# Message phase: slot codes stored once in DRAM as bytes and broadcast back per group, so one-hot pick matrices are built directly on VectorE

A Trainium2 kernel in raw Bass, reviewed for correctness before it was run.

## The reference

~~~python
import numpy as np
import jax
import jax.numpy as jnp
def _softmax(x, axis=-1):
    return jax.nn.softmax(x, axis=axis)
def _gelu(x):
    return jax.nn.gelu(x, approximate=True)
def _silu(x):
    return jax.nn.silu(x)
def _sigmoid(x):
    return jax.nn.sigmoid(x)
def _layernorm(x, axis=-1, eps=1e-05):
    m = jnp.mean(x, axis=axis, keepdims=True)
    v = jnp.var(x, axis=axis, keepdims=True)
    return (x - m) / jnp.sqrt(v + eps)
def _scatter_add(tgt, idx, src, axis=0):
    return tgt.at[idx].add(src)
def _segment_sum(src, seg, n):
    return jax.ops.segment_sum(src, seg, n)
kernel_name = 'mk_gnn_resnorm_d2_gnn_r32_40d893'
def setup_inputs(seed: int=0):
    np.random.seed(seed)
    _w = jnp.asarray
    def _rec_inputs():
        import jax
        import jax.numpy as jnp
        _gk = jax.random.key(seed)
        x = -0.0003713 + 1 * jax.random.normal(jax.random.fold_in(_gk, 1), (3125, 128), jnp.float32)
        src = jax.random.randint(jax.random.fold_in(_gk, 2), (100000,), 0, 3125, jnp.int32)
        dst = jnp.minimum((3125 * jax.random.uniform(jax.random.fold_in(_gk, 3), (100000,)) ** 2.0).astype(jnp.int32), 99999)
        _o = jnp.argsort(dst, stable=True)
        src = src[_o]
        dst = dst[_o]
        edge_attr_64 = -5.16925e-05 + 1.00005 * jax.random.normal(jax.random.fold_in(_gk, 11), (100000, 64), jnp.float32)
        edge_type_8 = jax.random.randint(jax.random.fold_in(_gk, 13), (100000,), 0, 8, jnp.int32)
        return (x, src, dst, edge_attr_64, edge_type_8)
    x, src, dst, edge_attr_64, edge_type_8 = _rec_inputs()
    def _L0_gnn_setup():
        import jax, jax.numpy as jnp
        import numpy as np
        N_NODES = 3125
        N_EDGES = 50000
        IN_CH = 128
        OUT_CH = 128
        EDGE_DIM = 64
        key = jax.random.key(seed)
        ks = jax.random.split(key, 7)
        x = jax.random.normal(ks[0], (N_NODES, IN_CH), dtype=jnp.float32)
        edge_index = jax.random.randint(ks[1], (2, N_EDGES), 0, N_NODES, dtype=jnp.int64)
        edge_attr = jax.random.normal(ks[2], (N_EDGES, EDGE_DIM), dtype=jnp.float32)
        lim1 = 1.0 / np.sqrt(IN_CH)
        W_lin = jax.random.uniform(ks[3], (IN_CH, OUT_CH), minval=-lim1, maxval=lim1, dtype=jnp.float32)
        b_lin = jax.random.uniform(ks[4], (OUT_CH,), minval=-lim1, maxval=lim1, dtype=jnp.float32)
        lim2 = 1.0 / np.sqrt(EDGE_DIM)
        W_edge = jax.random.uniform(ks[5], (EDGE_DIM, OUT_CH), minval=-lim2, maxval=lim2, dtype=jnp.float32)
        b_edge = jax.random.uniform(ks[6], (OUT_CH,), minval=-lim2, maxval=lim2, dtype=jnp.float32)
        return {'x': x, 'edge_index': edge_index, 'edge_attr': edge_attr, 'W_lin': W_lin, 'b_lin': b_lin, 'W_edge': W_edge, 'b_edge': b_edge}
    _L0_gnn_all = _L0_gnn_setup()
    _L0_gnn_in = {k: v for k, v in _L0_gnn_all.items() if k in ('W_lin', 'b_lin', 'W_edge', 'b_edge')}
    del _L0_gnn_all
    def _L1_gnn_setup():
        import jax, jax.numpy as jnp
        import numpy as np
        N = 3125
        E = 18750
        R = 8
        F = 128
        H = 128
        def rgcn_conv(x, src, dst, etype, W, root, bias):
            n, r = (x.shape[0], W.shape[0])
            msg = x[src]
            seg = dst * r + etype
            sums = jax.ops.segment_sum(msg, seg, num_segments=n * r)
            cnt = jax.ops.segment_sum(jnp.ones((src.shape[0],), dtype=x.dtype), seg, num_segments=n * r)
            h = (sums / jnp.maximum(cnt, 1.0)[:, None]).reshape(n, r, -1)
            return jnp.einsum('nrf,rfo->no', h, W) + x @ root + bias
        key = jax.random.key(seed)
        ks = jax.random.split(key, 12)
        s = 0.05
        x = jax.random.normal(ks[0], (N, F), dtype=jnp.float32)
        edge_index = jax.random.randint(ks[1], (2, E), 0, N, dtype=jnp.int64)
        edge_type = jnp.sort(jax.random.randint(ks[2], (E,), 0, R, dtype=jnp.int64))
        return {'x': x, 'edge_index': edge_index, 'edge_type': edge_type, 'W1': jax.random.normal(ks[3], (R, F, H), dtype=jnp.float32) * s, 'root1': jax.random.normal(ks[4], (F, H), dtype=jnp.float32) * s, 'b1': jax.random.normal(ks[5], (H,), dtype=jnp.float32) * s, 'W2': jax.random.normal(ks[6], (R, H, H), dtype=jnp.float32) * s, 'root2': jax.random.normal(ks[7], (H, H), dtype=jnp.float32) * s, 'b2': jax.random.normal(ks[8], (H,), dtype=jnp.float32) * s, 'W3': jax.random.normal(ks[9], (R, H, H), dtype=jnp.float32) * s, 'root3': jax.random.normal(ks[10], (H, H), dtype=jnp.float32) * s, 'b3': jax.random.normal(ks[11], (H,), dtype=jnp.float32) * s}
    _L1_gnn_all = _L1_gnn_setup()
    _L1_gnn_in = {k: v for k, v in _L1_gnn_all.items() if k in ('W1', 'root1', 'b1', 'W2', 'root2', 'b2', 'W3', 'root3', 'b3')}
    del _L1_gnn_all
    return {'x': x, 'src': src, 'dst': dst, 'edge_attr_64': edge_attr_64, 'edge_type_8': edge_type_8, 'L0_gnn_W_lin': _L0_gnn_in['W_lin'], 'L0_gnn_b_lin': _L0_gnn_in['b_lin'], 'L0_gnn_W_edge': _L0_gnn_in['W_edge'], 'L0_gnn_b_edge': _L0_gnn_in['b_edge'], 'L1_gnn_W1': _L1_gnn_in['W1'], 'L1_gnn_root1': _L1_gnn_in['root1'], 'L1_gnn_b1': _L1_gnn_in['b1'], 'L1_gnn_W2': _L1_gnn_in['W2'], 'L1_gnn_root2': _L1_gnn_in['root2'], 'L1_gnn_b2': _L1_gnn_in['b2'], 'L1_gnn_W3': _L1_gnn_in['W3'], 'L1_gnn_root3': _L1_gnn_in['root3'], 'L1_gnn_b3': _L1_gnn_in['b3']}
def reference(x, src, dst, edge_attr_64, edge_type_8, L0_gnn_W_lin, L0_gnn_b_lin, L0_gnn_W_edge, L0_gnn_b_edge, L1_gnn_W1, L1_gnn_root1, L1_gnn_b1, L1_gnn_W2, L1_gnn_root2, L1_gnn_b2, L1_gnn_W3, L1_gnn_root3, L1_gnn_b3):
    import jax
    import jax.numpy as jnp
    def _L0_gnn_ref(x, edge_index, edge_attr, W_lin, b_lin, W_edge, b_edge):
        import jax, jax.numpy as jnp
        import numpy as np
        N_NODES = 3125
        N_EDGES = 50000
        IN_CH = 128
        OUT_CH = 128
        EDGE_DIM = 64
        h = x @ W_lin + b_lin
        row, col = (edge_index[0], edge_index[1])
        x_j = h[col]
        msg = x_j + (edge_attr @ W_edge + b_edge)
        aggr = jax.ops.segment_sum(msg, row, num_segments=h.shape[0])
        return jax.nn.relu(aggr)
    def _L1_gnn_ref(x, edge_index, edge_type, W1, root1, b1, W2, root2, b2, W3, root3, b3):
        import jax, jax.numpy as jnp
        import numpy as np
        N = 3125
        E = 18750
        R = 8
        F = 128
        H = 128
        def rgcn_conv(x, src, dst, etype, W, root, bias):
            n, r = (x.shape[0], W.shape[0])
            msg = x[src]
            seg = dst * r + etype
            sums = jax.ops.segment_sum(msg, seg, num_segments=n * r)
            cnt = jax.ops.segment_sum(jnp.ones((src.shape[0],), dtype=x.dtype), seg, num_segments=n * r)
            h = (sums / jnp.maximum(cnt, 1.0)[:, None]).reshape(n, r, -1)
            return jnp.einsum('nrf,rfo->no', h, W) + x @ root + bias
        src, dst = (edge_index[0], edge_index[1])
        u = jax.nn.relu(rgcn_conv(x, src, dst, edge_type, W1, root1, b1))
        u = jax.nn.relu(rgcn_conv(u, src, dst, edge_type, W2, root2, b2))
        return rgcn_conv(u, src, dst, edge_type, W3, root3, b3)
    edge_index = jnp.stack([src, dst])
    x = _layernorm(x + _L0_gnn_ref(x, edge_index, edge_attr_64, L0_gnn_W_lin, L0_gnn_b_lin, L0_gnn_W_edge, L0_gnn_b_edge), axis=-1)
    x = _layernorm(x + _L1_gnn_ref(x, edge_index, edge_type_8, L1_gnn_W1, L1_gnn_root1, L1_gnn_b1, L1_gnn_W2, L1_gnn_root2, L1_gnn_b2, L1_gnn_W3, L1_gnn_root3, L1_gnn_b3), axis=-1)
    return x
_drawn_inputs = setup_inputs
def setup_inputs(seed=0):
    import zlib
    import numpy as np
    out = dict(_drawn_inputs(seed))
    spreads = {}
    factors = {}
    for name, (base, spread) in spreads.items():
        noise = np.random.default_rng([zlib.crc32(name.encode()), seed]).standard_normal(out[name].shape)
        drawn = base * np.exp(spread * noise) if base else spread * noise
        out[name] = jnp.asarray(drawn.astype(out[name].dtype))
    for name, factor in factors.items():
        out[name] = (out[name] * factor).astype(out[name].dtype)
    return out
~~~

## The kernel before

This version passed the check below.

Parts that the change does not touch are left out, as marked.

~~~python
from contextlib import ExitStack
import concourse.bass as bass
from concourse import mybir
F32 = mybir.dt.float32
F16 = mybir.dt.float16
BF16 = mybir.dt.bfloat16
I32 = mybir.dt.int32
ALU = mybir.AluOpType
ACT = mybir.ActivationFunctionType
AX = mybir.AxisListType
ET = mybir.EngineType
P = 128
D = 128
EA = 64
R = 8
EPS = 1e-5
CH = 8
CLAMPED = "a count of window starts at or before the tile, less one, cannot leave 0..NW-1"
BUCKET = "a count of bucket starts at or before the tile, less one, cannot leave 0..NW*R-1"
def ds(start, size):
    return bass.ds(start, size)
def gnn_resnorm(nc, x, src, dst, edge_attr, edge_type, W_lin, b_lin, W_edge, b_edge, W1, root1, b1,
                W2, root2, b2, W3, root3, b3, out):
    N = x.shape[0]
    E = src.shape[0]
    NW = -(-N // P)
    LAST = N - (NW - 1) * P
    COLS = -(-E // (P * CH * 2)) * CH * 2
    FULL = E - (P - 1) * COLS
    EC = COLS // CH
    TC = -(-(E // P + NW) // CH)
    TILES = TC * CH
    HT = TILES // 2
    HC = COLS // 2
    SLOTS = TILES * P
    EA1 = EA + 1
    SUM = D + EA1
    META = 3
    ZB = 8
    SPARE = TILES - (E + P - 1) // P
    PAY = EA + META
    FREE = 4095
    FREE_WIN = FREE >> 7
    CB = 11
    NB = 4
# ... lines 46 to 49 left out
    BLK = 4
    Q = NW * R // 2
    F = 2 * NW
    CELLS = Q * F
    PADDED = E + CELLS * (BLK - 1)
    SUPER = P * BLK
    NS = (PADDED + NW * (SUPER - BLK)) // SUPER
    NS = -(-NS // 10) * 10
    HI = NS * BLK
    TA = (PADDED + NW * R * (P - BLK)) // P
    TA = -(-TA // BLK) * BLK
    AG = TA // BLK
    TA3 = TA // 3
    SLOTS_A = TA * P
    JB = P // BLK
    KEYBITS = 13
    SORT_AT = 9400
    LOWEST = 71
    NOKEY = (1 << KEYBITS) - 1
    GC = 16
    GROUPS = COLS // GC
    GB = GC // 4
    F1 = F + 1
    LEAD = 18
    BUILDS = (EC - LEAD) // 2
    SPG = NS // (TC // NB)
    SPH = SPG // 2
    RB = 6
    assert Q == 100 and F == 50 and CELLS <= NOKEY and HI <= 1024 and TA % 3 == 0 and TA3 <= 512 and AG % 4 == 1
    assert COLS % GC == 0 and GROUPS % 2 == 1 and LEAD % 2 == 0 and EC % 2 == 0 and BUILDS % 2 == 0 and BUILDS < GROUPS
    assert NS == SPG * (TC // NB) and SPG % 4 == 2 and TA < 2048 and NS <= 512 and SPH * BLK * R * 3 <= 512
    ctx = ExitStack()
    with ctx:
        def sb(name, shape, dt=F32):
            return ctx.enter_context(nc.sbuf_tensor(name, shape, dt))
        def sem(name):
            return ctx.enter_context(nc.semaphore(name))
        slot_rows = nc.dram_tensor("slot_rows", [SLOTS + NW * P + COLS, PAY], F32).ap()
        slot_blocks = slot_rows.rearrange("(b r) f -> b (r f)", r=P // ZB)
        msgs = nc.dram_tensor("msgs", [SLOTS_A, D], F32).ap()
        msg_blocks = msgs.rearrange("(b k) f -> b (k f)", k=BLK)
        msg_groups = msgs.rearrange("(g i p) f -> g p i f", p=P, i=BLK)
        slot_chunks = slot_rows[0:SLOTS, :].rearrange("(i k p) f -> i p k f", p=P, k=CH)
        def words(tensor, start, size, dt=F32):
            return tensor[:, start:start + size] if dt == F32 else tensor[:, start:start + size].bitcast(dt)
        iota_h = sb("iota_h", [P, TA], F16)
        iota = sb("iota", [P, P])
        iota1 = sb("iota1", [P, P])
        ones = sb("ones", [P, P])
        ones_h = sb("ones_h", [P, P], F16)
        before = sb("before", [P, P])
        ident = sb("ident", [P, P])
        ident_h = sb("ident_h", [P, P], F16)
        half_h = sb("half_h", [P, P], F16)
        zeros = sb("zeros", [P, P // ZB * PAY])
        eps = sb("eps", [P, 1])
        not_same = sb("not_same", [P, 1])
        iota1_h = sb("iota1_h", [P, P], F16)
        part = sb("part", [P, 1])
        part_i = sb("part_i", [P, 1], I32)
        neg_lo = zeros[:, 0:NS]
        neg_w = zeros[:, NS:2 * NS]
        square = zeros[:, 2 * NS:2 * NS + 2 * P].rearrange("p (b m) -> p b m", b=2)
        block_of = sb("block_of", [P, JB, BLK], F16)
# ... lines 114 to 145 left out
        HALF = NW * COLS // 2
# ... lines 147 to 175 left out
        CS = CH * (D + PAY)
# ... lines 177 to 211 left out
        MID = 18816
        mid = sb("mid", [P, MID])
        at = 0
        def take(size, dt=F32):
            nonlocal at
            at += size
# ... lines 218 to 264 left out
        sums = take(NW * SUM)
        h = sums[:, 0:NW * D]
        nodes = take(NW * D)
        kept_hT = take(NW * P)
        w_rel = take(3 * (R + 1) * D).rearrange("p (l f) -> p l f", l=3)
        late = at
        a_sel = take(2 * BLK * P, F16).rearrange("p (b k m) -> p b k m", b=4, k=BLK)
        a_pick = take(2 * BLK * P).rearrange("p (b m) -> p b m", b=2)
        a_out = take(4 * BLK * D).rearrange("p (b f) -> p b f", b=4)
        at = late
        rows = take(RB * BLK * D).rearrange("p (b f) -> p b f", b=RB)
        b_sel = take(2 * BLK * P).rearrange("p (b k m) -> p b k m", b=2, k=BLK)
        at = MID - TILES
        assert at >= max(late, sort_end)
        tile_win = take(TILES, I32)[0:1, :]
        ps = ctx.enter_context(nc.psum_tensor("ps", [P, 8, 512], F32))
        ps_flat = ps[:, :, :].rearrange("p a b -> p (a b)")
        ACC = -(-NW * D // 512)
        DVE_BANKS = ACC // 2 + 1
        QT = ps[0:Q, 4, 0:256].bitcast(F16)
        BITS_T = ps[0:KEYBITS, 4, 256:512].bitcast(F16)
        LOOKED = [ps[:, 5 + 2 * par, 0:4 * F1].rearrange("p (c f) -> p c f", f=F1) for par in range(2)]
        TRN = [ps[:, 2 + par, 0:256].bitcast(F16) for par in range(2)]
        LOOK = ps[:, 4, 0:SPH * BLK * R * 3]
        A_TRN = [ps[:, par, 0:256].bitcast(F16) for par in range(2)]
        assert ACC == 7 and 2 * SUM <= 512 and CH == 8 and BLK == 4 and 4 * F1 <= 512
        names = ("tails_set iota_made zeros_made pool_const src_in dst_in type_in x_in w_in spare_cleared "
                 "to_clear_made last_cleared dve_step mask_made scan_made behind_made half_made rows_made "
                 "counts_ready offsets_ready term_made term_added start_turned started_made windows_made "
                 "meta_made staged bits_made hist_picked hist_used counted "
                 "rows_summed sums_made tiles_made starts_made cells_made edge_made a_started a_counted b_started "
                 "b_counted cell_picked cell_added diff_made prefix_made table_set masks_made "
                 "qf_picked d_picked turned_q bits_copied q_copied paired same_made looked_up "
                 "column_counted table_copied mult_made columns_used lo_picked hi_picked perm_used "
                 "sort_done slots_made slots_used idx_made "
                 "sel_made pair_made tile_added s_picked s_turned s_copied s_used s_looked s_taken b_weighted w_step "
                 "a_coded pos_step bias_made nodes_cleared chunk_begun n_staged n_turned n_copied n_made "
                 "n_taken n_stat bn_step stat_begun sd_made rstd_made h_made h_made_act h_turned h_copied "
                 "y_made y_taken_act y_taken_dve a_picked a_turned a_copied a_made a_taken_dve a_taken_act "
                 "b_picked b_squared b_picked_act b_used neg_made out_made out_in")
        S = {n: sem(n) for n in names.split()}
        ea_in_sem = [sem(f"ea_loaded{i}") for i in range(2)]
        scattered = [sem(f"scattered{i}") for i in range(NB)]
        slots_in = [sem(f"slots_in{i}") for i in range(NB)]
        gathered = [[sem(f"gathered{i}_{half}") for half in range(2)] for i in range(NB)]
        stored = [sem(f"stored{i}") for i in range(4)]
        b_gathered = [sem(f"b_gathered{i}") for i in range(RB)]
        sums_of = ps[0:Q, 5, :]
        bucket_of = tile_bucket[0:1, :, :].rearrange("p q t -> p (q t)")
        NCONST = 12
        block = ctx.enter_context(nc.Block())
        def stored_before(l, b):
            return 16 * l * -(-(AG - b) // 4)
        def b_gathered_before(l, b):
            return 16 * l * -(-(NS - b) // RB)
        def taken_before(l, par):
            return l * -(-(AG - par) // 2)
        def column(picks, c):
            return picks[:, c // 2, :, c % 2]
        def wait_used(eng, semaphore, value):
            if not (isinstance(value, int) and value <= 0):
                eng.wait_ge(semaphore, value)
        def in_turns(eng, n, body, turns=2):
            for i in range(turns):
                body(i, i, 0)
# ... lines 330 to 334 left out
        def staggered(eng, n, stages):
# ... lines 336 to 348 left out
            for s in range(end, last):
                step(s)
        def in_turns_ahead(eng, n, early, late, turns=2):
            early(0, 0, 0)
            for i in range(turns):
# ... lines 354 to 359 left out
            late(n - 1, 0, n // turns)
        def in_turns_led(eng, n, early, late, turns, lead):
            end = (n - lead) // turns
            for i in range(lead):
# ... lines 364 to 371 left out
            for i in range(end * turns, n):
                if i + lead < n:
                    early(i + lead, (i + lead) % turns, (i + lead) // turns)
                late(i, i % turns, i // turns)
        def over_groups(body, eng, first, ranges, last):
            for g in range(first):
                body(g, g % 2, g // 2, g)
# ... lines 379 to 391 left out
        def _(sp):
            def edges(k, v, done):
                for p0, p1, n in ((0, 112, COLS), (112, 127, COLS), (127, 128, FULL)):
                    sp.dma_start(raw[p0:p1, k, 0:n],
                                 v[p0 * COLS:(p1 - 1) * COLS + n].rearrange("(p c) -> p c", c=n)
                                 ).then_inc(done, 16)
            sp.wait_ge(S["tails_set"], 1)
            edges(0, src, S["src_in"])
# ... lines 400 to 421 left out
            def load_x():
                sp.wait_ge(S["nodes_cleared"], 1)
                sp.dma_start(nodes[:, 0:(NW - 1) * D].rearrange("p (w f) -> p w f", f=D),
                             x[0:(NW - 1) * P, :].rearrange("(w p) f -> p w f", p=P)).then_inc(S["x_in"], 16)
# ... lines 426 to 439 left out
            def load_slots(i, b, n):
                sp.wait_ge(S["slots_used"], i + 1)
                sp.dma_start(slots[b][:, :, D:D + PAY],
                             slot_chunks[ds(i, 1), :, :, :].squeeze(0)
                             ).then_inc(slots_in[b], 16)
                if isinstance(i, int) and i == NB - 1:
                    load_x()
                    load_weights()
            in_turns(sp, TC, load_slots, NB)
            for l in range(3):
                def store_msgs(g, b, n):
                    par = b % 2
                    done = S["a_taken_act"] if par else S["a_taken_dve"]
                    sp.wait_ge(done, taken_before(l, par) + (2 * n + b // 2 + 1))
                    sp.dma_start(msg_groups[ds(g, 1), :, :, :].squeeze(0),
                                 a_out[:, b, :].rearrange("p (i f) -> p i f", f=D)).then_inc(stored[b], 16)
                in_turns(sp, AG, store_msgs, 4)
            for w in range(0, NW - 1, 8):
                sp.wait_ge(S["out_made"], w + 8)
                sp.dma_start(out[w * P:(w + 8) * P, :].rearrange("(w p) f -> p w f", p=P),
                             h[:, w * D:(w + 8) * D].rearrange("p (w f) -> p w f", f=D)).then_inc(S["out_in"], 16)
            sp.wait_ge(S["out_made"], NW)
            sp.dma_start(out[(NW - 1) * P:N, :], h[0:LAST, (NW - 1) * D:NW * D]).then_inc(S["out_in"], 16)
            sp.wait_ge(S["out_in"], 16 * (NW // 8 + 1))
        @block.gpsimd
        def _(pool):
# ... lines 466 to 514 left out
            for l in range(3):
                for b in range(4):
                    pool.wait_ge(stored[b], stored_before(l + 1, b))
                for s in range(NS):
                    wait_used(pool, S["b_used"], l * NS + s - RB + 1 if l or s >= RB else 0)
# ... lines 520 to 524 left out
        def _(act):
            act.sem_inc(S["staged"], 6)
            act.sem_inc(S["y_taken_act"], 2)
            def copy(o, i, func=ACT.Copy, **kw):
                return nc.scalar.activation(o, i, func, **kw)
            def build_rows(i, par, loaded, b, n):
# ... lines 531 to 539 left out
                if isinstance(i, int) and i == 0:
                    act.wait_ge(S["rows_made"], 1)
                copy(row_st[:, b, :], row_of[:, ds(i * CH, CH)]).then_inc(S["staged"], 1)
            act.wait_ge(S["pool_const"], NCONST)
            copy(half_h[:, :], ident[:, :], scale=0.5).then_inc(S["half_made"], 1)
            for i in range(LEAD):
                build_rows(i, i % 2, i // 2, i % NB, i // NB)
            def copy_table(c, q):
                act.wait_ge(S["column_counted"], c + 1)
                copy(table[:, q % 2, :], ps[0:Q, 2, 0:F]).then_inc(S["table_copied"], 1)
            def copy_bits(n, q):
                act.wait_ge(S["turned_q"], n + 1)
                copy(bitsT, BITS_T).then_inc(S["bits_copied"], 1)
            def copy_q(n, q):
                copy(pick_qT[:, q, :], QT).then_inc(S["q_copied"], 1)
            def copy_same(n, q):
                act.wait_ge(S["paired"], n + 1)
                copy(same[:, q, :], ps[:, 6, :], ACT.Relu, bias=not_same[:, 0:1]).then_inc(S["same_made"], 1)
            def rank_group(g, par, pair, g0):
                if g0 < BUILDS:
# ... lines 560 to 579 left out
            def make_idx(i, b, n):
                act.wait_ge(slots_in[b], 16 * n + 16)
                copy(idx_st[:, b, :], slots[b][:, :, D + EA + 2]).then_inc(S["idx_made"], 1)
            def copy_turned(i, b, n):
                for s, par, _, _ in steps_of(i, b, n):
                    act.wait_ge(S["s_turned"], s + 1)
                    wait_used(act, S["s_looked"], s - 1)
                    copy(sel_sT[:, par, :], TRN[par]).then_inc(S["s_copied"], 1)
            in_turns_ahead(act, TC, make_idx, copy_turned, NB)
            act.wait_ge(S["tile_added"], TILES + CH)
            def stage_sums(w, b, n):
                act.wait_ge(S["n_turned"], w + 1)
                copy(win_st[:, b % 2, :], sums[:, ds(w * SUM, SUM)]).then_inc(S["n_staged"], 1)
            def copy_turned_sums(w, b, n):
                par = b % 2
                act.wait_ge(S["n_turned"], w + 3)
                act.wait_ge(S["n_made"], w + 1)
                copy(hT[:, par, :], ps[:, 6, 0:P])
                copy(hT[0:EA1, 2 + par, :], ps[0:EA1, 6, P:2 * P]).then_inc(S["n_copied"], 1)
            def root_of_window_var(w, b, n):
                act.wait_ge(S["bn_step"], w + 1)
# ... lines 601 to 603 left out
            for l in range(3):
                for w in range(NW + 1):
                    if w < NW:
                        act.wait_ge(S["h_turned"], l * NW + w + 1)
                        copy(kept_hT[:, w * P:(w + 1) * P], ps[:, w % 2, 0:P], ACT.Relu if l else ACT.Copy
                             ).then_inc(S["h_copied"], 1)
                    if w:
                        act.wait_ge(S["y_made"], l * NW + w)
                        copy(y_of[:, 0:R // 2, w - 1, :], ps[:, 2 + 2 * ((w - 1) % 2), :].rearrange(
                            "p (r f) -> p r f", f=D)).then_inc(S["y_taken_act"], 1)
                def copy_pick(g, b, n):
                    par = b % 2
                    act.wait_ge(S["a_turned"], g + (l * AG + 1))
                    wait_used(act, S["a_made"], g + (l * AG - 1))
                    copy(a_pick[:, par, :], A_TRN[par]).then_inc(S["a_copied"], 1)
                def take_odd(g, b, n):
                    if b % 2:
                        act.wait_ge(S["a_made"], g + (l * AG + 1))
                        wait_used(act, stored[b], 16 * n + stored_before(l, b))
                        copy(a_out[:, b, :], ps[:, 2 + b, :]).then_inc(S["a_taken_act"], 1)
                in_turns_ahead(act, AG, copy_pick, take_odd, 4)
                if l == 0:
                    act.wait_ge(S["neg_made"], 1)
                for b in range(4):
                    act.wait_ge(stored[b], stored_before(l + 1, b))
                def square_of(s, b, n):
                    wait_used(act, S["b_picked_act"], s + (l * NS - 1))
                    copy(square[:, b % 2, :], iota[:, :], ACT.Square, bias=neg_lo[:, ds(s, 1)]
                         ).then_inc(S["b_squared"], 1)
                def pick_last(s, b, n):
# ... lines 634 to 638 left out
                if l < 2:
                    act.wait_ge(S["b_used"], NS * (l + 1))
                    for b in range(DVE_BANKS, ACC):
                        n = min(512, NW * D - 512 * b)
                        copy(h[:, 512 * b:512 * b + n], ps[:, b, 0:n]).then_inc(S["h_made_act"], 1)
            act.wait_ge(S["bn_step"], NW * 2)
            nc.scalar.activation(rstd[:, :], mv[:, :].rearrange("p (w t) -> p w t", t=2)[:, :, 1],
                                 ACT.Sqrt, bias=eps[:, 0:1]).then_inc(S["sd_made"], 1)
        @block.tensor
        def _(pe):
# ... lines 649 to 658 left out
            def add(o, a, b):
                return nc.tensor.matmul(o, a, b, start=False, stop=False, skip_group_check=True)
            def whole(o, a, b):
                return nc.tensor.matmul(o, a, b, start=True, stop=True, skip_group_check=True)
            def values(table, at, size, limit, why):
# ... lines 664 to 671 left out
            whole(ps[:, 5, 0:NW], before[:, :], counts[:, :])
            whole(ps[:, 5, 256:256 + NW], ones[:, :], counts[:, :]).then_inc(S["offsets_ready"], 1)
            pe.wait_ge(S["behind_made"], 1)
            for q in range(2):
# ... lines 676 to 685 left out
            in_turns(pe, NW, add_terms)
            nc.tensor.transpose(ps[0:NW, 5, 0:P], start_tile[:, :], ident[:, :]).then_inc(S["start_turned"], 1)
            pe.wait_ge(S["started_made"], 1)
            for q in range(2):
# ... lines 690 to 702 left out
            whole(sums_of[:, 64:64 + F], m_rhb, nblk)
            whole(sums_of[:, 128:128 + F], m_rh, nblk).then_inc(S["sums_made"], 1)
            pe.wait_ge(S["tiles_made"], 1)
            whole(sums_of[:, 200:201], m_ew, tw)
            whole(sums_of[:, 201:202], m_rl, tac[:, F - 1:F]).then_inc(S["starts_made"], 1)
            pe.wait_ge(S["cells_made"], 1)
            whole(sums_of[:, 210:211], m_sh, comb[:, F - 1:F])
            nc.tensor.transpose(ps[0:F, 5, 256:256 + Q], ta_start, ident[0:Q, 0:Q]).then_inc(S["edge_made"], 1)
            nc.tensor.matmul(ps[0:Q, 2, 0:F], ident[0:Q, 0:Q], tab0, start=True, stop=False, skip_group_check=True
                             ).then_inc(S["column_counted"], 1)
# ... lines 713 to 718 left out
            pe.wait_ge(S["b_started"], 1)
            whole(ps[:, 4, 0:NS], ones[0:Q, :], started_b).then_inc(S["b_counted"], 1)
            for f in range(F):
                pe.wait_ge(S["cell_picked"], f + 1)
                add(ps[:, 6, 0:NS], pick_j[:, f % 2, :], pick_s[:, f % 2, :]).then_inc(S["cell_added"], 1)
            pe.wait_ge(S["diff_made"], 1)
            whole(ps[:, 5, 0:NS], upto, diff)
            whole(ps[:, 5, 256:256 + NS], ones[:, :], diff).then_inc(S["prefix_made"], 1)
            pe.wait_ge(S["table_set"], 1)
            clear((0, 1))
# ... lines 729 to 823 left out
            def general(i, b, n):
                steps = steps_of(i, b, n)
                pe.wait_ge(S["sel_made"], i + 1)
                for half in range(2):
# ... lines 828 to 836 left out
                        pe.wait_ge(S["pair_made"], i * (CH // 2) + CH // 2)
                        pe.sem_inc(S["slots_used"], 1)
                    for at in steps[1:] if half else steps[:1]:
                        step(*at)
            in_turns(pe, TC, general, NB)
            look_back(NS - 1, (NS - 1) % 2, SPG - 1, TC // NB - 1)
            pe.wait_ge(S["bias_made"], 1)
            pe.wait_ge(S["w_in"], 16 * 13)
            def turn_sums(w, b, n):
                pe.wait_ge(S["n_staged"], w + 1)
                nc.tensor.transpose(ps[:, 6, 0:P], win_st[:, b % 2, 0:D], ident[:, :])
                nc.tensor.transpose(ps[0:EA1, 6, P:2 * P], win_st[:, b % 2, D:SUM], ident[:, :]
                                    ).then_inc(S["n_turned"], 1)
            def node_sums(w, b, n):
                pe.wait_ge(S["n_copied"], w + 1)
                wait_used(pe, S["n_taken"], w)
                nc.tensor.matmul(ps[:, 7, 0:D], hT[:, b % 2, :], w_lin[:, :], start=True, stop=False)
                nc.tensor.matmul(ps[:, 7, 0:D], hT[0:EA1, 2 + b % 2, :], w_ea[:, :], start=False,
                                 stop=True).then_inc(S["n_made"], 1)
            pe.wait_ge(S["a_coded"], 1)
            staggered(pe, NW, ((turn_sums, 0), (node_sums, 0)))
            for l in range(3):
                if l:
                    pe.wait_ge(S["h_made_act"], (ACC - DVE_BANKS) * l)
                for w in range(NW + 1):
                    if w < NW:
                        pe.wait_ge(S["h_made"], w + 1 if l == 0 else NW + DVE_BANKS * l)
                        wait_used(pe, S["h_copied"], l * NW + w - 1)
                        nc.tensor.transpose(ps[:, w % 2, 0:P], (h if l else nodes)[:, w * D:(w + 1) * D], ident[:, :]
                                            ).then_inc(S["h_turned"], 1)
                    if w:
                        pe.wait_ge(S["h_copied"], l * NW + w)
                        pe.wait_ge(S["y_taken_act"], l * NW + w)
                        pe.wait_ge(S["y_taken_dve"], l * NW + w)
                        for q in range(2):
                            m = whole(ps[:, 2 + 2 * ((w - 1) % 2) + q, :], kept_hT[:, (w - 1) * P:w * P],
                                      w_rel[:, l, 512 * q:512 * (q + 1)])
                        m.then_inc(S["y_made"], 1)
                pe.wait_ge(S["y_taken_act"], NW * (l + 1) + 2)
                pe.wait_ge(S["y_taken_dve"], NW * (l + 1) + 2)
                def turn_picks(g, b, n):
                    par = b % 2
                    pe.wait_ge(S["a_picked"], g + (l * AG + 1))
                    wait_used(pe, S["a_copied"], g + (l * AG - 1))
                    for k in range(BLK):
                        t = nc.tensor.transpose(A_TRN[par][:, P * k:P * (k + 1)], a_sel[:, b, k, :], ident_h[:, :])
                    t.then_inc(S["a_turned"], 1)
                def make_msgs(g, b, n):
                    par = b % 2
                    at = values(bucket_of, g * BLK, BLK, NW * R - 1, BUCKET)
                    pe.wait_ge(S["a_copied"], g + (l * AG + 1))
                    wait_used(pe, S["a_taken_act"] if par else S["a_taken_dve"],
                              2 * n + (b // 2 + taken_before(l, par) - 1))
                    for k in range(BLK):
                        m = whole(ps[:, 2 + b, P * k:P * (k + 1)], a_pick[:, par, P * k:P * (k + 1)],
                                  y_sb[:, ds(at[k] * D, D)])
                    m.then_inc(S["a_made"], 1)
                in_turns_ahead(pe, AG, turn_picks, make_msgs, 4)
                pe.wait_ge(S["a_taken_act"], taken_before(l + 1, 1))
                pe.wait_ge(S["a_taken_dve"], taken_before(l + 1, 0))
                for w in range(NW):
                    nc.tensor.matmul(ps_flat[:, w * D:(w + 1) * D], kept_hT[:, w * P:(w + 1) * P],
                                     w_rel[:, l, R * D:(R + 1) * D], start=w % 4 == 0, stop=False,
                                     skip_group_check=True)
                for bank in range(ACC):
                    n = min(512, NW * D - 512 * bank)
                    add(ps[:, bank, 0:n], ones[0:1, :], bias[l][:, :].unsqueeze(1).to_broadcast([1, n // D, D]))
                def relational(s, b, n):
                    w, = values(super_win, s, 1, NW - 1, CLAMPED)
# ... lines 906 to 913 left out
        def _(dve):
# ... lines 915 to 938 left out
            def rank(between):
                bits(key[:, :], raw[:, 0, :], 7, ALU.arith_shift_right)
                then(v.tensor_copy(win_h[:, :], key[:, :]))
                def mask(w):
                    v.tensor_scalar(in_win[:, ds(w * COLS, COLS)], win_h[:, :], iota_w[:, ds(w, 1)], None,
                                    ALU.is_equal).then_inc(S["mask_made"], 1)
                def scan(w):
                    at = ds(w * COLS, COLS)
# ... lines 947 to 1020 left out
            def in_pairs(values):
                return values.rearrange("p (c t) -> p c t", t=2)
            def pick_qf(g, par, done):
                pick_of(pick_q[par], in_pairs(q_h[:, ds(g * GC, GC)]), Q)
                pick_of(pick_f[par][:, :, 0:F, :], in_pairs(f_h[:, ds(g * GC, GC)]), F).then_inc(S[done], 1)
            def pick_hist(g, par, n):
                dve.wait_ge(S["hist_used"], g + 1)
# ... lines 1028 to 1060 left out
            then(v.scalar_tensor_tensor(m_winb, iota[0:Q, 0:Q], pq, m_win, ALU.is_gt, ALU.mult))
            then(v.tensor_scalar(m_rh, col_lo[0:Q, :], lo, None, ALU.is_equal))
            then(v.scalar_tensor_tensor(m_rhb, iota[0:Q, 0:Q], pq, m_rh, ALU.is_gt, ALU.mult))
            then(v.tensor_scalar(m_ew, col_hi[0:Q, :], hi, part_lo0[0:Q, 0:1], ALU.is_gt, ALU.mult))
            then(v.tensor_scalar(m_rl, col_lo[0:Q, :], pq, None, ALU.is_gt))
            then(v.tensor_scalar(m_sh, iota[0:Q, 0:Q], part1[0:Q, 0:1], None, ALU.is_equal))
            then(v.tensor_scalar(upto[:, :], iota[:, :], part[:, 0:1], None, ALU.is_ge))
            then(v.tensor_scalar(type_of, iota[0:Q, 0:F], float(NW), None, ALU.is_ge))
            then(v.tensor_scalar(type_of, type_of, part_r[0:Q, 0:1], None, ALU.add))
            then(v.tensor_scalar(later4, before[:, :].unsqueeze(1).to_broadcast([P, 4, P]), -1.0, 2.0,
                                 ALU.add, ALU.mult))
            then(v.tensor_copy(iota1_h[:, :], iota1[:, :]))
            for k in range(BLK):
                then(v.tensor_copy(block_of[:, :, k], iota[:, 0:JB]))
            dve.wait_ge(S["hist_used"], GROUPS + 2)
            then(v.tensor_scalar(cell_i, ps[0:Q, 2, 0:F], float(BLK - 1), None, ALU.add))
            bits(cell_i, cell_i, 2, ALU.arith_shift_right)
            then(v.tensor_copy(nblk, cell_i))
# ... lines 1079 to 1116 left out
            for f in range(F):
# ... lines 1118 to 1120 left out
                v.tensor_scalar(pick_s[:, f % 2, :], iota_w[0:Q, 0:NS], s_f[:, f:f + 1], delta[:, f:f + 1],
                                ALU.is_equal, ALU.mult).then_inc(S["cell_picked"], 1)
                if f == 1:
                    dve.wait_ge(S["a_counted"], BLK)
# ... lines 1125 to 1163 left out
            def place(g, par):
                def wait_step(k):
                    dve.wait_ge(S["pos_step"], 7 * g + k)
                dve.wait_ge(S["mult_made"], GB * g + GB)
                v.tensor_reduce(pos_f[:, :], looked[:, par, :, :], AX.X, ALU.add).then_inc(S["pos_step"], 1)
                wait_step(1)
                v.tensor_copy(pos_i[:, :], pos_f[:, :]).then_inc(S["pos_step"], 1)
                wait_step(2)
                v.tensor_scalar(pos_a[:, :], pos_i[:, :], 9, 2, ALU.arith_shift_right, ALU.logical_shift_left
                                ).then_inc(S["pos_step"], 1)
                v.tensor_scalar(pos_b[:, :], pos_i[:, :], BLK - 1, None, ALU.bitwise_and).then_inc(S["pos_step"], 1)
                v.tensor_scalar(pos_c[:, :], pos_i[:, :], 2, P - 1, ALU.arith_shift_right, ALU.bitwise_and
                                ).then_inc(S["pos_step"], 1)
                wait_step(5)
                v.scalar_tensor_tensor(hi_f[:, par, :], pos_a[:, :], 1.0, pos_b[:, :], ALU.mult, ALU.add
                                       ).then_inc(S["pos_step"], 1)
                v.tensor_copy(lo_f[:, par, :, :], in_pairs(pos_c[:, :])).then_inc(S["pos_step"], 1)
            def sort_picks(g, par, pair, g0):
                for b in range(GB):
# ... lines 1183 to 1188 left out
                    if g0 >= 2:
                        for i in range(4):
                            c = GC * g + (4 * b + i - 2 * GC)
                            dve.wait_ge(S["perm_used"], c + 1)
                            v.tensor_scalar(pick_hi[:, i, :], iota_h[:, 0:HI], hi_f[:, par, 4 * b + i:4 * b + i + 1],
                                            mult[:, ds(c, 1)], ALU.is_equal, ALU.mult).then_inc(S["hi_picked"], 1)
                    if b == 1 and 1 <= g0 <= GROUPS:
                        dve.wait_ge(S["pos_step"], 7 * g)
                        wait_used(dve, S["perm_used"], GC * g + (4 - 2 * GC) if g0 >= 2 else 0)
                        pick_of(pick_lo[:, 1 - par, :, :, :], lo_f[:, 1 - par, :, :], P).then_inc(S["lo_picked"], 1)
# ... lines 1199 to 1227 left out
            then(v.memset(sums[:, :], 0.0))
            v.memset(nodes[:, (NW - 1) * D:NW * D], 0.0).then_inc(S["nodes_cleared"], 1)
            def one_hots(i, b, n):
                par = b % 2
# ... lines 1232 to 1272 left out
            def take_chunk(i, b, n):
# ... lines 1274 to 1289 left out
                for at in steps[2:]:
                    pick_step(*at)
            in_turns_ahead(dve, TC, one_hots, take_chunk, NB)
            weigh(NS // SPH - 1)
            last_of = lambda t: t[:, :].rearrange("p (s k) -> p s k", k=BLK)[:, :, BLK - 1]
            dve.wait_ge(S["b_weighted"], NS // SPH)
            v.tensor_scalar(neg_lo, last_of(slot_lo), -1.0, None, ALU.mult)
            v.tensor_scalar(neg_w, last_of(slot_w), -1.0, None, ALU.mult).then_inc(S["neg_made"], 1)
            dve.wait_ge(S["s_used"], NS + 2)
            for q in range(3):
                m = v.tensor_copy(a_code[:, q * TA3:(q + 1) * TA3], ps[:, 5 + q, 0:TA3])
            m.then_inc(S["a_coded"], 1)
            dve.wait_ge(S["w_in"], 16 * 13)
            v.tensor_tensor(w_ea[EA:EA1, :], b_two[EA:EA1, 0, :], b_two[EA:EA1, 1, :], ALU.add
                            ).then_inc(S["bias_made"], 1)
            dve.wait_ge(S["x_in"], 32)
            def add_node_sums(w, b, n):
                dve.wait_ge(S["n_made"], w + 3)
                at = nodes[:, ds(w * D, D)]
                v.scalar_tensor_tensor(at, ps[:, 7, 0:D], 0.0, at, ALU.max, ALU.add).then_inc(S["n_taken"], 1)
# ... lines 1310 to 1323 left out
            for l in range(3):
                for w in range(NW):
                    dve.wait_ge(S["y_made"], l * NW + w + 1)
                    v.tensor_copy(y_of[:, R // 2:R, w, :], ps[:, 3 + 2 * (w % 2), :].rearrange("p (r f) -> p r f", f=D)
                                  ).then_inc(S["y_taken_dve"], 1)
                def pick_slots(g, b, n):
                    par = b % 2
                    wait_used(dve, S["a_turned"], g + (l * AG - 3))
                    v.tensor_tensor(a_sel[:, b, :, :], iota1_h[:, :].unsqueeze(1).to_broadcast([P, BLK, P]),
                                    a_code[:, ds(g * BLK, BLK)].unsqueeze(2).to_broadcast([P, BLK, P]), ALU.is_equal
                                    ).then_inc(S["a_picked"], 1)
                def take_even(g, b, n):
                    if b % 2 == 0:
                        dve.wait_ge(S["a_made"], g + (l * AG + 1))
                        wait_used(dve, stored[b], 16 * n + stored_before(l, b))
                        v.tensor_copy(a_out[:, b, :], ps[:, 2 + b, :]).then_inc(S["a_taken_dve"], 1)
                in_turns_led(dve, AG, pick_slots, take_even, 4, 3)
                for b in range(4):
                    dve.wait_ge(stored[b], stored_before(l + 1, b))
                def weighted_one_hots(s, b, n):
                    wait_used(dve, S["b_used"], s + (l * NS - 1))
                    for k in range(BLK - 1):
                        m = v.tensor_scalar(b_sel[:, b % 2, k, :], iota[:, 0:P], slot_lo[:, ds(s * BLK + k, 1)],
                                            slot_w[:, ds(s * BLK + k, 1)], ALU.is_equal, ALU.mult)
                    m.then_inc(S["b_picked"], 1)
                in_turns(dve, NS, weighted_one_hots, RB)
                dve.wait_ge(S["b_used"], NS * (l + 1))
                if l < 2:
# ... lines 1352 to 1372 left out
_INS = ["x", "src", "dst", "edge_attr_64", "edge_type_8", "L0_gnn_W_lin", "L0_gnn_b_lin", "L0_gnn_W_edge",
        "L0_gnn_b_edge", "L1_gnn_W1", "L1_gnn_root1", "L1_gnn_b1", "L1_gnn_W2", "L1_gnn_root2", "L1_gnn_b2",
        "L1_gnn_W3", "L1_gnn_root3", "L1_gnn_b3"]
def kernel(**inputs):
# ... lines 1377 to 1382 left out
    for name in _INS:
        a = _np.ascontiguousarray(inputs[name])
        arrays[f"in_{name}_dram"] = a
        args.append(nc.dram_tensor(f"in_{name}_dram", a.shape, _mybir.dt.from_np(a.dtype), kind="ExternalInput").ap())
    shape = inputs["x"].shape
    args.append(nc.dram_tensor("out_dram", shape, _mybir.dt.float32, kind="ExternalOutput").ap())
# ... lines 1389 to 1392 left out
~~~

## The change

Each relational layer used to compare slot codes into a one-hot, transpose it on TensorE and copy it out of PSUM on ScalarE before the message matmuls. The change transposes the code table once, casts it to bytes and stores it in a DRAM table. SyncE then loads each group's 512 codes back, broadcast to all 128 partitions, through eight buffers that reuse `a_code` and `iota_h`. One VectorE `tensor_scalar` compares them with the partition index and writes the transposed pick matrix directly, which removes the per-group transposes and copies.

~~~diff
--- before.py
+++ after.py
@@ -2,8 +2,9 @@
 import concourse.bass as bass
 from concourse import mybir
 F32 = mybir.dt.float32
 F16 = mybir.dt.float16
+U8 = mybir.dt.uint8
 BF16 = mybir.dt.bfloat16
 I32 = mybir.dt.int32
 ALU = mybir.AluOpType
 ACT = mybir.ActivationFunctionType
@@ -85,8 +86,10 @@
         def sem(name):
             return ctx.enter_context(nc.semaphore(name))
         slot_rows = nc.dram_tensor("slot_rows", [SLOTS + NW * P + COLS, PAY], F32).ap()
         slot_blocks = slot_rows.rearrange("(b r) f -> b (r f)", r=P // ZB)
+        codes = nc.dram_tensor("codes", [-(-TA // P) * P, P], U8).ap()
+        code_groups = codes[0:TA, :].rearrange("(g k) p -> g (k p)", k=BLK)
         msgs = nc.dram_tensor("msgs", [SLOTS_A, D], F32).ap()
         msg_blocks = msgs.rearrange("(b k) f -> b (k f)", k=BLK)
         msg_groups = msgs.rearrange("(g i p) f -> g p i f", p=P, i=BLK)
         slot_chunks = slot_rows[0:SLOTS, :].rearrange("(i k p) f -> i p k f", p=P, k=CH)
@@ -103,9 +106,8 @@
         half_h = sb("half_h", [P, P], F16)
         zeros = sb("zeros", [P, P // ZB * PAY])
         eps = sb("eps", [P, 1])
         not_same = sb("not_same", [P, 1])
-        iota1_h = sb("iota1_h", [P, P], F16)
         part = sb("part", [P, 1])
         part_i = sb("part_i", [P, 1], I32)
         neg_lo = zeros[:, 0:NS]
         neg_w = zeros[:, NS:2 * NS]
@@ -267,11 +269,13 @@
         nodes = take(NW * D)
         kept_hT = take(NW * P)
         w_rel = take(3 * (R + 1) * D).rearrange("p (l f) -> p l f", l=3)
         late = at
-        a_sel = take(2 * BLK * P, F16).rearrange("p (b k m) -> p b k m", b=4, k=BLK)
-        a_pick = take(2 * BLK * P).rearrange("p (b m) -> p b m", b=2)
+        a_pick = take(4 * BLK * P).rearrange("p (b m) -> p b m", b=4)
+        code_st = take(4 * BLK * D)[:, 0:-(-TA // P) * P // 4].bitcast(U8)
+        at -= 4 * BLK * D
         a_out = take(4 * BLK * D).rearrange("p (b f) -> p b f", b=4)
+        a_codes = [t[:, :].bitcast(U8)[:, q * BLK * P:(q + 1) * BLK * P] for t in (a_code, iota_h) for q in range(4)]
         at = late
         rows = take(RB * BLK * D).rearrange("p (b f) -> p b f", b=RB)
         b_sel = take(2 * BLK * P).rearrange("p (b k m) -> p b k m", b=2, k=BLK)
         at = MID - TILES
@@ -285,9 +289,9 @@
         BITS_T = ps[0:KEYBITS, 4, 256:512].bitcast(F16)
         LOOKED = [ps[:, 5 + 2 * par, 0:4 * F1].rearrange("p (c f) -> p c f", f=F1) for par in range(2)]
         TRN = [ps[:, 2 + par, 0:256].bitcast(F16) for par in range(2)]
         LOOK = ps[:, 4, 0:SPH * BLK * R * 3]
-        A_TRN = [ps[:, par, 0:256].bitcast(F16) for par in range(2)]
+        CODES_T = ps[:, 2:4, :].rearrange("p a b -> p (a b)").bitcast(F16)
         assert ACC == 7 and 2 * SUM <= 512 and CH == 8 and BLK == 4 and 4 * F1 <= 512
         names = ("tails_set iota_made zeros_made pool_const src_in dst_in type_in x_in w_in spare_cleared "
                  "to_clear_made last_cleared dve_step mask_made scan_made behind_made half_made rows_made "
                  "counts_ready offsets_ready term_made term_added start_turned started_made windows_made "
@@ -297,25 +301,28 @@
                  "qf_picked d_picked turned_q bits_copied q_copied paired same_made looked_up "
                  "column_counted table_copied mult_made columns_used lo_picked hi_picked perm_used "
                  "sort_done slots_made slots_used idx_made "
                  "sel_made pair_made tile_added s_picked s_turned s_copied s_used s_looked s_taken b_weighted w_step "
-                 "a_coded pos_step bias_made nodes_cleared chunk_begun n_staged n_turned n_copied n_made "
+                 "a_coded codes_turned codes_made codes_stored pos_step bias_made nodes_cleared chunk_begun n_staged n_turned n_copied n_made "
                  "n_taken n_stat bn_step stat_begun sd_made rstd_made h_made h_made_act h_turned h_copied "
-                 "y_made y_taken_act y_taken_dve a_picked a_turned a_copied a_made a_taken_dve a_taken_act "
+                 "y_made y_taken_act y_taken_dve a_picked a_made a_taken_dve a_taken_act "
                  "b_picked b_squared b_picked_act b_used neg_made out_made out_in")
         S = {n: sem(n) for n in names.split()}
         ea_in_sem = [sem(f"ea_loaded{i}") for i in range(2)]
         scattered = [sem(f"scattered{i}") for i in range(NB)]
         slots_in = [sem(f"slots_in{i}") for i in range(NB)]
         gathered = [[sem(f"gathered{i}_{half}") for half in range(2)] for i in range(NB)]
         stored = [sem(f"stored{i}") for i in range(4)]
+        code_in = [sem(f"code_in{i}") for i in range(8)]
         b_gathered = [sem(f"b_gathered{i}") for i in range(RB)]
         sums_of = ps[0:Q, 5, :]
         bucket_of = tile_bucket[0:1, :, :].rearrange("p q t -> p (q t)")
         NCONST = 12
         block = ctx.enter_context(nc.Block())
         def stored_before(l, b):
             return 16 * l * -(-(AG - b) // 4)
+        def code_in_before(l, b):
+            return 16 * l * -(-(AG - b) // 8)
         def b_gathered_before(l, b):
             return 16 * l * -(-(NS - b) // RB)
         def taken_before(l, par):
             return l * -(-(AG - par) // 2)
@@ -445,16 +452,27 @@
                 if isinstance(i, int) and i == NB - 1:
                     load_x()
                     load_weights()
             in_turns(sp, TC, load_slots, NB)
+            last = TA // P
+            sp.wait_ge(S["codes_made"], 2)
+            sp.dma_start(codes[0:last * P, :].rearrange("(q t) p -> t q p", t=P),
+                         code_st[:, 0:last * P].rearrange("t (q p) -> t q p", p=P)).then_inc(S["codes_stored"], 16)
+            sp.dma_start(codes[last * P:TA, :], code_st[0:TA - last * P, last * P:(last + 1) * P]
+                         ).then_inc(S["codes_stored"], 16)
+            sp.wait_ge(S["codes_stored"], 32)
             for l in range(3):
+                def load_codes(g, b, n):
+                    wait_used(sp, S["a_picked"], g + (l * AG - 7))
+                    sp.dma_start(a_codes[b], code_groups[ds(g, 1), :].to_broadcast([P, BLK * P])
+                                 ).then_inc(code_in[b], 16)
                 def store_msgs(g, b, n):
                     par = b % 2
                     done = S["a_taken_act"] if par else S["a_taken_dve"]
-                    sp.wait_ge(done, taken_before(l, par) + (2 * n + b // 2 + 1))
+                    sp.wait_ge(done, taken_before(l, par) + (4 * n + b // 2 + 1))
                     sp.dma_start(msg_groups[ds(g, 1), :, :, :].squeeze(0),
-                                 a_out[:, b, :].rearrange("p (i f) -> p i f", f=D)).then_inc(stored[b], 16)
-                in_turns(sp, AG, store_msgs, 4)
+                                 a_out[:, b % 4, :].rearrange("p (i f) -> p i f", f=D)).then_inc(stored[b % 4], 16)
+                in_turns_led(sp, AG, load_codes, store_msgs, 8, 7)
             for w in range(0, NW - 1, 8):
                 sp.wait_ge(S["out_made"], w + 8)
                 sp.dma_start(out[w * P:(w + 8) * P, :].rearrange("(w p) f -> p w f", p=P),
                              h[:, w * D:(w + 8) * D].rearrange("p (w f) -> p w f", f=D)).then_inc(S["out_in"], 16)
@@ -610,19 +628,14 @@
                     if w:
                         act.wait_ge(S["y_made"], l * NW + w)
                         copy(y_of[:, 0:R // 2, w - 1, :], ps[:, 2 + 2 * ((w - 1) % 2), :].rearrange(
                             "p (r f) -> p r f", f=D)).then_inc(S["y_taken_act"], 1)
-                def copy_pick(g, b, n):
-                    par = b % 2
-                    act.wait_ge(S["a_turned"], g + (l * AG + 1))
-                    wait_used(act, S["a_made"], g + (l * AG - 1))
-                    copy(a_pick[:, par, :], A_TRN[par]).then_inc(S["a_copied"], 1)
                 def take_odd(g, b, n):
                     if b % 2:
                         act.wait_ge(S["a_made"], g + (l * AG + 1))
                         wait_used(act, stored[b], 16 * n + stored_before(l, b))
                         copy(a_out[:, b, :], ps[:, 2 + b, :]).then_inc(S["a_taken_act"], 1)
-                in_turns_ahead(act, AG, copy_pick, take_odd, 4)
+                in_turns(act, AG, take_odd, 4)
                 if l == 0:
                     act.wait_ge(S["neg_made"], 1)
                 for b in range(4):
                     act.wait_ge(stored[b], stored_before(l + 1, b))
@@ -839,8 +852,13 @@
                     for at in steps[1:] if half else steps[:1]:
                         step(*at)
             in_turns(pe, TC, general, NB)
             look_back(NS - 1, (NS - 1) % 2, SPG - 1, TC // NB - 1)
+            pe.wait_ge(S["a_coded"], 1)
+            for q in range(-(-TA // P)):
+                n = min(P, TA - q * P)
+                t = nc.tensor.transpose(CODES_T[0:n, q * P:(q + 1) * P], a_code[:, q * P:q * P + n], ident_h[:, :])
+            t.then_inc(S["codes_turned"], 1)
             pe.wait_ge(S["bias_made"], 1)
             pe.wait_ge(S["w_in"], 16 * 13)
             def turn_sums(w, b, n):
                 pe.wait_ge(S["n_staged"], w + 1)
@@ -852,9 +870,8 @@
                 wait_used(pe, S["n_taken"], w)
                 nc.tensor.matmul(ps[:, 7, 0:D], hT[:, b % 2, :], w_lin[:, :], start=True, stop=False)
                 nc.tensor.matmul(ps[:, 7, 0:D], hT[0:EA1, 2 + b % 2, :], w_ea[:, :], start=False,
                                  stop=True).then_inc(S["n_made"], 1)
-            pe.wait_ge(S["a_coded"], 1)
             staggered(pe, NW, ((turn_sums, 0), (node_sums, 0)))
             for l in range(3):
                 if l:
                     pe.wait_ge(S["h_made_act"], (ACC - DVE_BANKS) * l)
@@ -873,26 +890,19 @@
                                       w_rel[:, l, 512 * q:512 * (q + 1)])
                         m.then_inc(S["y_made"], 1)
                 pe.wait_ge(S["y_taken_act"], NW * (l + 1) + 2)
                 pe.wait_ge(S["y_taken_dve"], NW * (l + 1) + 2)
-                def turn_picks(g, b, n):
-                    par = b % 2
-                    pe.wait_ge(S["a_picked"], g + (l * AG + 1))
-                    wait_used(pe, S["a_copied"], g + (l * AG - 1))
-                    for k in range(BLK):
-                        t = nc.tensor.transpose(A_TRN[par][:, P * k:P * (k + 1)], a_sel[:, b, k, :], ident_h[:, :])
-                    t.then_inc(S["a_turned"], 1)
                 def make_msgs(g, b, n):
                     par = b % 2
                     at = values(bucket_of, g * BLK, BLK, NW * R - 1, BUCKET)
-                    pe.wait_ge(S["a_copied"], g + (l * AG + 1))
+                    pe.wait_ge(S["a_picked"], g + (l * AG + 1))
                     wait_used(pe, S["a_taken_act"] if par else S["a_taken_dve"],
                               2 * n + (b // 2 + taken_before(l, par) - 1))
                     for k in range(BLK):
-                        m = whole(ps[:, 2 + b, P * k:P * (k + 1)], a_pick[:, par, P * k:P * (k + 1)],
+                        m = whole(ps[:, 2 + b, P * k:P * (k + 1)], a_pick[:, b, P * k:P * (k + 1)],
                                   y_sb[:, ds(at[k] * D, D)])
                     m.then_inc(S["a_made"], 1)
-                in_turns_ahead(pe, AG, turn_picks, make_msgs, 4)
+                in_turns(pe, AG, make_msgs, 4)
                 pe.wait_ge(S["a_taken_act"], taken_before(l + 1, 1))
                 pe.wait_ge(S["a_taken_dve"], taken_before(l + 1, 0))
                 for w in range(NW):
                     nc.tensor.matmul(ps_flat[:, w * D:(w + 1) * D], kept_hT[:, w * P:(w + 1) * P],
@@ -1068,9 +1078,8 @@
             then(v.tensor_scalar(type_of, iota[0:Q, 0:F], float(NW), None, ALU.is_ge))
             then(v.tensor_scalar(type_of, type_of, part_r[0:Q, 0:1], None, ALU.add))
             then(v.tensor_scalar(later4, before[:, :].unsqueeze(1).to_broadcast([P, 4, P]), -1.0, 2.0,
                                  ALU.add, ALU.mult))
-            then(v.tensor_copy(iota1_h[:, :], iota1[:, :]))
             for k in range(BLK):
                 then(v.tensor_copy(block_of[:, :, k], iota[:, 0:JB]))
             dve.wait_ge(S["hist_used"], GROUPS + 2)
             then(v.tensor_scalar(cell_i, ps[0:Q, 2, 0:F], float(BLK - 1), None, ALU.add))
@@ -1298,8 +1307,14 @@
             dve.wait_ge(S["s_used"], NS + 2)
             for q in range(3):
                 m = v.tensor_copy(a_code[:, q * TA3:(q + 1) * TA3], ps[:, 5 + q, 0:TA3])
             m.then_inc(S["a_coded"], 1)
+            dve.wait_ge(S["codes_turned"], 1)
+            whole_tiles = TA // P * P
+            v.tensor_scalar(code_st[:, 0:whole_tiles], CODES_T[:, 0:whole_tiles], 1.0, None, ALU.mult
+                            ).then_inc(S["codes_made"], 1)
+            rest = (slice(0, TA - whole_tiles), slice(whole_tiles, whole_tiles + P))
+            v.tensor_scalar(code_st[rest], CODES_T[rest], 1.0, None, ALU.mult).then_inc(S["codes_made"], 1)
             dve.wait_ge(S["w_in"], 16 * 13)
             v.tensor_tensor(w_ea[EA:EA1, :], b_two[EA:EA1, 0, :], b_two[EA:EA1, 1, :], ALU.add
                             ).then_inc(S["bias_made"], 1)
             dve.wait_ge(S["x_in"], 32)
@@ -1327,18 +1342,18 @@
                     v.tensor_copy(y_of[:, R // 2:R, w, :], ps[:, 3 + 2 * (w % 2), :].rearrange("p (r f) -> p r f", f=D)
                                   ).then_inc(S["y_taken_dve"], 1)
                 def pick_slots(g, b, n):
                     par = b % 2
-                    wait_used(dve, S["a_turned"], g + (l * AG - 3))
-                    v.tensor_tensor(a_sel[:, b, :, :], iota1_h[:, :].unsqueeze(1).to_broadcast([P, BLK, P]),
-                                    a_code[:, ds(g * BLK, BLK)].unsqueeze(2).to_broadcast([P, BLK, P]), ALU.is_equal
+                    dve.wait_ge(code_in[b], 16 * n + (code_in_before(l, b) + 16))
+                    wait_used(dve, S["a_made"], g + (l * AG - 3))
+                    v.tensor_scalar(a_pick[:, b % 4, :], a_codes[b], -1.0, part[:, 0:1], ALU.add, ALU.is_equal
                                     ).then_inc(S["a_picked"], 1)
                 def take_even(g, b, n):
                     if b % 2 == 0:
                         dve.wait_ge(S["a_made"], g + (l * AG + 1))
-                        wait_used(dve, stored[b], 16 * n + stored_before(l, b))
-                        v.tensor_copy(a_out[:, b, :], ps[:, 2 + b, :]).then_inc(S["a_taken_dve"], 1)
-                in_turns_led(dve, AG, pick_slots, take_even, 4, 3)
+                        wait_used(dve, stored[b % 4], 16 * (2 * n + b // 4) + stored_before(l, b % 4))
+                        v.tensor_copy(a_out[:, b % 4, :], ps[:, 2 + b % 4, :]).then_inc(S["a_taken_dve"], 1)
+                in_turns_led(dve, AG, pick_slots, take_even, 8, 3)
                 for b in range(4):
                     dve.wait_ge(stored[b], stored_before(l + 1, b))
                 def weighted_one_hots(s, b, n):
                     wait_used(dve, S["b_used"], s + (l * NS - 1))
~~~

## The check

The check is the build for the chip, then a run in the instruction-level simulator with its race detector on. The run must end, and the outputs must be finite and agree with the reference within bounds. The ways it can end:

A. it passes
B. a data race: two accesses to the same memory (SBUF, PSUM or DRAM) that nothing orders, a PSUM bank conflict among them
C. a semaphore race: a wait that different increments can meet, or an increment or clear that is not ordered with a wait and can change what the wait sees
D. deadlock or hang: instructions wait on each other for ever, whether the build finds the cycle, the simulator stops, or the run times out
E. NaN or inf turns up in an output or on the way
F. wrong values: finite, but they differ from the reference by more than the check allows
G. a read of memory that was never written or still holds another tile's data, or an access out of bounds
H. the build refuses the kernel: no space, an operand or instruction that the hardware rules do not allow, or a check of the builder such as low-precision accumulation
I. the chip stops the program with an error

## The review, before the run

The shapes give NW=25, TA=1092, AG=273, TA//P=8 with 68 left over, NS=250 and TC=101.

**Layout.**
- The transposes give `CODES_T[t, q*128+p] = a_code[p, q*128+t]`.
- The two stores keep that order, so `codes[t, p] = a_code[p, t]`. Group g's broadcast row is then `codes[4g+k, p]` at column `k*128+p`.
- The old path gave `a_pick[m, k*128+p] = (m+1 == code)`. The new one tests `code - 1 == part`, which is the same matrix.
- Codes that mattered were 1..128, exact in fp16 and uint8. Code 0 becomes -1 and matches nothing.

**PSUM banks 2 and 3.**
- `CODES_T` fills bank 2 (1024 fp16) and 256 bytes of bank 3. Each 128-column transpose stays inside one bank.
- The former users are the `TRN` copies on ScalarE. The last `look_back` needs those copies, and PE also waits `a_coded`.
- VectorE reads after `codes_turned`. PE next writes these banks for `y_made`, behind `h_made`, which comes later on VectorE.
- The last 68 tiles are handled as `[0:68]` in the transpose, cast and store, so no unwritten row is read.

**`code_st` over `a_out`.**
- If `sums` starts at word 0, `late` is 14681 and `code_st` is words 16729..17017. That is clear of `tile_win` at 18008; `a_out` ends at 18777, within MID=18816.
- SP waits `codes_stored` 32 before any load. The first `a_out` write follows load, pick and matmul, for VectorE and ScalarE alike.

**`a_codes` over `a_code` and `iota_h`.**
- Four 512-byte pieces fit the 2184 bytes of a row.
- SP waits `codes_made` 2, which follows `codes_turned`, so PE has finished with `a_code` and VectorE's earlier uses of `iota_h` are past. No shown code reads `iota_h` later.

**Loads against picks.**
- Load g waits `a_picked >= l*273 + g - 7`, meaning pick g-8 is done.
- At a layer start, buffer 0 was last used by group 272, which l*273-7 alone does not cover. SP has already waited for group 272's `a_taken_dve` in `store_msgs`, and that follows its pick on VectorE. Buffers 1..7 are covered by the count.
- `code_in_before` gives 35 loads for b=0 and 34 for the others, which matches 273 groups. A load on b never overlaps the previous load's wait.

**`a_pick`, four buffers.**
- The pick waits `a_made >= l*273 + g - 3`, so group g-4 is finished.
- Across layers VectorE waits all `stored`, then `b_used` NS*(l+1), so the overlaid `rows` are also done. Pool waits all `stored` before overwriting `a_pick`.

**Eight-turn arithmetic.**
- In `store_msgs` the parity index of 8n+b is 4n+b//2, plus 1 for completion.
- In `take_even` the use index is 2n+b//4.
- PE and ScalarE stay on four turns with their old formulas.

**Deadlock.** SP issues load i+7 before store i and needs picks only through i-1. VectorE issues pick i+3 before take i and needs matmuls only through i-1. Load i+3 precedes store i-4. The chain always advances, remainders 264..272 included.

**Build.** The named and listed semaphores total about 149, under the 256 on the core, of which some are reserved. Each DMA has equal dtypes on both sides, so the cast stays off the SP queue, as the skill's DMA page requires. Source broadcast is allowed. Mixing an immediate and a pointer scalar looks legal. `iota1_h` is removed, and no shown line still names it.

**Least trust.** The reuse of `iota_h` and the removal of `iota1_h` depend partly on lines not shown. The dynamic-row broadcast in `code_groups[ds(g, 1), :].to_broadcast(...)` is a form the shown code had not used on DRAM.

Chances: A 80%, B 6%, C 1%, D 2%, E 1%, F 3%, G 2%, H 4%, I 1%.

Forecast: A.

## The result

The version passed the check. It also gave the right result on a Trainium2 chip.

## Why

The result shows the version passes as a whole. The points below come from the printed code, and no variant was run.

**Same pick matrix.** The transposes put `a_code[p, q*128+t]` at row t, column q*128+p of `CODES_T`. The stores keep that as `codes[q*128+t, p]`, so group g's row holds `codes[4g+k, p]` at column k*128+p. The compare `-1.0, part[:, 0:1], ALU.add, ALU.is_equal` marks row m where code-1 equals m. The old path gave the same after transposing `iota1_h == a_code`. Codes 1..128 are exact in fp16 and uint8, and 0 becomes -1 and matches no partition. Dropping the -1.0 would move the picks up by one row and lose code 128: finite, wrong values (not run).

**DRAM table.** `sp.wait_ge(S["codes_stored"], 32)` covers both stores before the first load. The Trainium skill's DMA page says a shared queue does not order a DMA behind one whose bytes it reads. Without this wait the loads could read old bytes (not run).

**Buffers in `a_code` and `iota_h`.** SP waits `codes_made` 2, which VectorE gives after `codes_turned`, so the PE reads of `a_code` are over. Load g then waits `g + (l * AG - 7)`, which means picks through g-8 are done, and g-8 is the last user of that buffer.

At a layer start, load 0 waits only for 266 picks, while buffer 0 was last read by group 272. SP's preceding `store_msgs` for 272 waits for `a_taken_dve`, and that take follows pick 272 in VectorE's code. Within a layer the same order helps too: for g of 8 or more, SP issues load g behind store g-8, and that store waits for a take that needs pick g-8. The count is therefore backed by a second wait; taken alone, -8 would leave pick g-8 out.

**Counts over eight turns.** With g = 8n+b, the same-parity index g//2 is `4 * n + b // 2`, and the use of output buffer b%4 is g//4, or `2 * n + b // 4`. PE and ScalarE kept four turns and their old formulas. Keeping `2 * n` in `store_msgs` could have sent out `a_out` before it was refilled (not run). The loads per buffer are 35 for b=0 and 34 for the rest, as `code_in_before` says.

**Lead of 7 against lead of 3.** In VectorE's code, pick i+3 stands before take i. In SP's code, load i+7 stands before store i, so load i+3 never stands behind store i.

With a lead of 2 on SP, the order would be load 2, store 0, load 3. Store 0 would wait for take 0. Take 0 stands behind pick 3 on VectorE, and pick 3 would wait for load 3, which stands behind store 0. That would be a deadlock (not run).

**`a_pick`.** Pick g waits `a_made` for `g + (l * AG - 3)`, so the matmuls of g-4 are done with the buffer. Across layers VectorE also waits for all `stored` and for `b_used`, which frees the overlaid `rows` and `b_sel`.

**PSUM banks 2 and 3.** The nine 128-column fp16 transposes fill bank 2 and 256 bytes of bank 3, and none crosses the boundary. VectorE's casts come before `add_node_sums` in its code. PE waits on `n_taken` in `node_sums` before the first `y_made` matmul reaches those banks.

**Not settled by the evidence.** Left-out lines hold the body of `look_back`, which the review trusts to wait for the last `TRN` copies, the allocation of `a_code` and other users of `iota_h`. The pass shows no fault there, but not which line closes each. The bound on `a_code` is inferred from the old compare. No timing is shown, so the gain in speed is open.

## On a chip

A simulator pass leaves open how the real TensorE lays 2-byte transposes into PSUM; the skill's PSUM page says they go two slots to a 4-byte word, which is safe here because each run in `CODES_T` has unit step, 128 elements and an aligned start. The run on a Trainium2 chip gave the right result, so for these inputs that is settled, but one run does not show every DMA timing.

## The review in hindsight

The forecast was right. A central step was the count of load g against pick g-8, with the layer-start case worked out separately: buffer 0's last reader, group 272, is not covered by 266 picks but is covered by SP's own `store_msgs` wait. The review did not say that the `store_msgs` waits cover the later loads of a layer as well. The eight-turn formulas and the order of leads were also worked out with numbers.

Two steps were thinner than they read. For banks 2 and 3 the review leaned on `h_made`, whose increment is not printed. The printed `n_taken` wait in `node_sums` closes the same gap.

For memory it noted that `code_st` is clear of `tile_win` and that `a_out` ends within MID. It did not say that `a_out` itself runs over `tile_win` from word 18008. That overlap is not new: the old 1024+1024+2048 words and the new 2048+2048 end at the same place.

## What to carry to other kernels

When one loop's turn count changes while its partners keep theirs, derive every wait again from the group number: same-parity index, buffer index, and uses before this layer. When a load loop and a store loop share one queue, check that the load's lead is at least the consumer's lead, or an in-order wait can close a cycle. When a table makes a round trip through DRAM, look for a wait on the full completion count of all its stores before the first load, because the queue does not order them. At each outer-loop restart, check the last reader of every reused buffer separately, since the steady-state count may fall short of it.
